# Copying the second half of each token group from input to output in DRAM with two transfers in flight

A Trainium2 kernel in raw Bass, reviewed for correctness before it was run.

## The reference

~~~python
import numpy as np
import jax
import jax.numpy as jnp
def _softmax(x, axis=-1):
    return jax.nn.softmax(x, axis=axis)
def _gelu(x):
    return jax.nn.gelu(x, approximate=True)
def _silu(x):
    return jax.nn.silu(x)
def _sigmoid(x):
    return jax.nn.sigmoid(x)
def _layernorm(x, axis=-1, eps=1e-05):
    m = jnp.mean(x, axis=axis, keepdims=True)
    v = jnp.var(x, axis=axis, keepdims=True)
    return (x - m) / jnp.sqrt(v + eps)
def _scatter_add(tgt, idx, src, axis=0):
    return tgt.at[idx].add(src)
def _segment_sum(src, seg, n):
    return jax.ops.segment_sum(src, seg, n)
kernel_name = 'mk_adaln_ffn_d1_seqx_r4_611d1b'
def setup_inputs(seed: int=0):
    np.random.seed(seed)
    _w = jnp.asarray
    def _rec_inputs():
        import jax
        import jax.numpy as jnp
        _rk = jax.random.key(seed)
        x = -7.109e-05 + 0.9999 * jax.random.normal(jax.random.fold_in(_rk, 1), (64, 64, 1024), jnp.float32)
        _lenS = 64 - jax.random.randint(jax.random.fold_in(_rk, 7), (64,), 0, max(1, 64 // 4) + 1, jnp.int32)
        _lenS2 = 64 - jax.random.randint(jax.random.fold_in(_rk, 8), (64,), 0, max(1, 64 // 4) + 1, jnp.int32)
        itok_B_0_15 = jax.random.randint(jax.random.fold_in(_rk, 11), (64,), 0, 16, jnp.int32)
        return (x, itok_B_0_15)
    x, itok_B_0_15 = _rec_inputs()
    def _L0_cond_setup():
        import jax, jax.numpy as jnp
        import numpy as np
        NUM_CONDITIONS = 16
        IN_CH = 64
        OUT_CH = 64
        B = 64
        T = 1024
        key = jax.random.key(seed)
        k_x, k_w, k_c = jax.random.split(key, 3)
        x = jax.random.normal(k_x, (B, IN_CH, T), dtype=jnp.float32)
        bound = float(np.sqrt(6.0 / IN_CH))
        weights = jax.random.uniform(k_w, (NUM_CONDITIONS, IN_CH, OUT_CH), dtype=jnp.float32, minval=-bound, maxval=bound)
        condition = jax.random.randint(k_c, (B,), 0, NUM_CONDITIONS, dtype=jnp.int64)
        return {'x': x, 'weights': weights, 'condition': condition}
    _L0_cond_all = _L0_cond_setup()
    _L0_cond_in = {k: v for k, v in _L0_cond_all.items() if k in ('weights',)}
    del _L0_cond_all
    def _L0_ffn_setup():
        import jax, jax.numpy as jnp
        import numpy as np
        TOP_K = 2
        key = jax.random.key(seed)
        k0, k1, k2 = jax.random.split(key, 3)
        B, S, D, H, E = (4, 512, 1024, 1024, 8)
        sc = 1.0 / np.sqrt(D).astype(np.float32)
        x = jax.random.normal(k0, (B, S, D), dtype=jnp.float32)
        W_gate = jax.random.normal(k1, (D, E), dtype=jnp.float32) * sc
        b_gate = jnp.zeros((E,), dtype=jnp.float32)
        W_e = jax.random.normal(k2, (E, D, H), dtype=jnp.float32) * sc
        b_e = jnp.zeros((E, H), dtype=jnp.float32)
        return {'x': x, 'W_gate': W_gate, 'b_gate': b_gate, 'W_e': W_e, 'b_e': b_e}
    _L0_ffn_all = _L0_ffn_setup()
    _L0_ffn_in = {k: v for k, v in _L0_ffn_all.items() if k in ('W_gate', 'b_gate', 'W_e', 'b_e')}
    del _L0_ffn_all
    return {'x': x, 'itok_B_0_15': itok_B_0_15, 'L0_cond_weights': _L0_cond_in['weights'], 'L0_ffn_W_gate': _L0_ffn_in['W_gate'], 'L0_ffn_b_gate': _L0_ffn_in['b_gate'], 'L0_ffn_W_e': _L0_ffn_in['W_e'], 'L0_ffn_b_e': _L0_ffn_in['b_e']}
def reference(x, itok_B_0_15, L0_cond_weights, L0_ffn_W_gate, L0_ffn_b_gate, L0_ffn_W_e, L0_ffn_b_e):
    import jax
    import jax.numpy as jnp
    def _L0_cond_ref(x, weights, condition):
        import jax, jax.numpy as jnp
        import numpy as np
        NUM_CONDITIONS = 16
        IN_CH = 64
        OUT_CH = 64
        B = 64
        T = 1024
        W = weights[condition]
        return jnp.einsum('bct,bcd->bdt', x, W)
    def _L0_ffn_ref(x, W_gate, b_gate, W_e, b_e):
        import jax, jax.numpy as jnp
        import numpy as np
        TOP_K = 2
        logits = x @ W_gate + b_gate
        _, top_idx = jax.lax.top_k(logits, TOP_K)
        y_all = jax.nn.relu(jnp.einsum('bsd,edh->bseh', x, W_e) + b_e)
        y = jnp.take_along_axis(y_all, top_idx[..., None], axis=2)
        return y.mean(axis=2)
    x = x + _L0_ffn_ref(_L0_cond_ref(x, L0_cond_weights, itok_B_0_15), L0_ffn_W_gate, L0_ffn_b_gate, L0_ffn_W_e, L0_ffn_b_e)
    return x
_drawn_inputs = setup_inputs
def setup_inputs(seed=0):
    import zlib
    import numpy as np
    out = dict(_drawn_inputs(seed))
    spreads = {'L0_ffn_b_gate': (0.0, 0.1), 'L0_ffn_b_e': (0.0, 0.1)}
    factors = {}
    for name, (base, spread) in spreads.items():
        noise = np.random.default_rng([zlib.crc32(name.encode()), seed]).standard_normal(out[name].shape)
        drawn = base * np.exp(spread * noise) if base else spread * noise
        out[name] = jnp.asarray(drawn.astype(out[name].dtype))
    for name, factor in factors.items():
        out[name] = (out[name] * factor).astype(out[name].dtype)
    return out
~~~

## The kernel before

This version passed the check below.

~~~python
from contextlib import ExitStack
import numpy as np
import concourse.bass as bass
from concourse import mybir
from concourse.alu_op_type import AluOpType as ALU
P = 128
F32, F32R, BF16 = mybir.dt.float32, mybir.dt.float32r, mybir.dt.bfloat16
I32, U32 = mybir.dt.int32, mybir.dt.uint32
ACTF = mybir.ActivationFunctionType
AX = mybir.AxisListType
BANK = 512
class Chain:
    def __init__(self, eng, sem):
        self.eng, self.sem, self.base, self.n = eng, sem, 0, 0
    def turn(self, base):
        self.base, self.n = base, 0
    def __call__(self, ins):
        self.n += 1
        ins.then_inc(self.sem, 1)
        self.eng.wait_ge(self.sem, self.base + self.n)
def build(nc, x, itok, cond_w, gate_w, gate_b, exp_w, exp_b, out, y_dram, table):
    B, C, D = x.shape
    NCOND = cond_w.shape[0]
    E, _, H = exp_w.shape
    TOK = B * C
    PAIR = P // C
    KD = D // P
    NH = H // BANK
    NTILE = TOK // P
    G = 4
    NG = NTILE // G
    STORED = 2
    TPE = TOK // P
    NT = 2 * TOK // P + E - 1
    NL = NT + 2
    COLS = E * TPE
    ACOLS = COLS + TPE + E
    RAW = 4
    HALF = RAW * H
    SURE = 2 * TOK // P
    x_rows = x.rearrange("b c t -> (b c) t")
    w_rows = exp_w.rearrange("e (k p) h -> (e k p) h", p=P)
    with ExitStack() as both:
        def sb(ctx, name, shape, dt=F32):
            return ctx.enter_context(nc.sbuf_tensor(name, shape, dt))
        def pb(ctx, name, shape, dt=F32):
            return ctx.enter_context(nc.psum_tensor(name, shape, dt))
        def sem(name):
            return both.enter_context(nc.semaphore(name))
        w_hi = sb(both, "w_hi", [P, 4 * HALF], F32R)
        w_lo = sb(both, "w_lo", [P, 4 * HALF], F32R)
        raw = sb(both, "raw", [P, RAW, H])
        rows = sb(both, "rows", [P, G, D])
        idx_g = sb(both, "idx_g", [P, 2], U32)
        ident = sb(both, "ident", [P, P])
        idx_all = sb(both, "idx_all", [P, ACOLS], U32)
        tile_e = sb(both, "tile_e", [1, NL], I32)
        tile_s = sb(both, "tile_s", [1, NL], I32)
        tiles_n = sb(both, "tiles_n", [1, 1], I32)
        tile_c = sb(both, "tile_c", [1, NL], I32)
        s_raw = [sem(f"s_raw{i}") for i in range(RAW)]
        s_dve = sem("s_dve")
        s_hi = sem("s_hi")
        s_split = sem("s_split")
        s_yg = [sem(f"s_yg{i}") for i in range(2)]
        s_ixg = sem("s_ixg")
        s_copy = sem("s_copy")
        s_sp = sem("s_sp")
        s_step = sem("s_step")
        def load_chunk(sp, row, k):
            sp.dma_start(raw[:, k % RAW, :], w_rows[bass.ds(row, P), :]).then_inc(s_raw[k % RAW], 16)
        def split_hi(act, h):
            for k in range(RAW):
                at = (h % 4) * HALF + k * H
                act.wait_ge(s_raw[k], h * 16 + 16)
                nc.scalar.copy(w_hi[:, bass.ds(at, H)], raw[:, k, :]).then_inc(s_hi, 1)
        def split_lo(dve, h):
            for k in range(RAW):
                at = (h % 4) * HALF + k * H
                dve.wait_ge(s_raw[k], h * 16 + 16)
                dve.wait_ge(s_hi, h * RAW + (k + 1))
                nc.vector.tensor_tensor(w_lo[:, bass.ds(at, H)], raw[:, k, :], w_hi[:, bass.ds(at, H)],
                                        ALU.subtract).then_inc(s_split, 1)
        def gather(pool, t, slot):
            c = pool.value_load(tile_c[0:1, bass.ds(t, 1)], min_val=0, max_val=ACOLS - 1)
            nc.gpsimd.tensor_copy(idx_g[:, slot:slot + 1], idx_all[:, bass.ds(c, 1)]).then_inc(s_ixg, 1)
            pool.wait_ge(s_ixg, t + 1)
            pool.sem_inc(s_step, 1)
            pool.indirect_dma_start(
                out=rows[:, slot, :], out_offset=None, in_=y_dram,
                in_offset=bass.IndirectOffsetOnAxis(ap=idx_g[:, slot:slot + 1], axis=0)
            ).then_inc(s_yg[slot], 16)
        with ExitStack() as ph:
            xs = rows
            ys = sb(ph, "ys", [P, G, D])
            bd = sb(ph, "bd", [P, G, P])
            cw = sb(ph, "cw", [P, NCOND, C])
            cond = sb(ph, "cond", [1, B], I32)
            wg = sb(ph, "wg", [P, KD, E])
            wg2 = sb(ph, "wg2", [P, KD, 2 * E], F32R)
            stack = sb(ph, "stack", [2 * E, E])
            LT = sb(ph, "LT", [2 * E, G * P])
            gb = sb(ph, "gb", [P, E])
            zero = raw[:, 0, :]
            warm = sb(ph, "warm", [1, 2])
            spare = raw[:, 1, 0:COLS].bitcast(U32)
            before = sb(ph, "before", [P, P], BF16)
            ones = sb(ph, "ones", [P, P], BF16)
            ones_f = sb(ph, "ones_f", [P, P])
            rev_i = sb(ph, "rev_i", [P, E], I32)
            rev = sb(ph, "rev", [P, E])
            it_i = sb(ph, "it_i", [1, NL], I32)
            it_f = sb(ph, "it_f", [1, NL])
            toks = sb(ph, "toks", [P, 2, G], U32)
            L = sb(ph, "L", [P, G, E])
            L2 = sb(ph, "L2", [P, G, E])
            eq = sb(ph, "eq", [P, G, E])
            top = sb(ph, "top", [P, G])
            w12 = sb(ph, "w12", [P, 2, G])
            oh = sb(ph, "oh", [P, 2, G, E])
            mask = sb(ph, "mask", [P, G, E], BF16)
            seen = sb(ph, "seen", [P, G + 1, E], BF16)
            picked = sb(ph, "picked", [P, 2, G, E])
            rank_f = sb(ph, "rank_f", [P, 2, G])
            rank = sb(ph, "rank", [P, 2, G], I32)
            rank_tile = sb(ph, "rank_tile", [P, 2, G], I32)
            rank_row = sb(ph, "rank_row", [P, 2, G], I32)
            col = sb(ph, "col", [P, 2, G])
            adr = sb(ph, "adr", [P, 2, 2, G], U32)
            cnt_f = sb(ph, "cnt_f", [1, E])
            cnt_i = sb(ph, "cnt_i", [1, E], I32)
            ntile_i = sb(ph, "ntile_i", [1, E], I32)
            ntile = sb(ph, "ntile", [1, E])
            base = sb(ph, "base", [1, E + 1])
            jump = sb(ph, "jump", [1, E])
            lists = cw[0:1, :, :].rearrange("p n c -> p (n c)")
            ge, gej = (lists[:, i * NL * (E - 1):(i + 1) * NL * (E - 1)].rearrange("p (t e) -> p t e", e=E - 1)
                       for i in range(2))
            sums = sb(ph, "sums", [1, 2, NL])
            halves = sb(ph, "halves", [1, NL])
            psY = [pb(ph, f"psY{i}", [P, D]) for i in range(2)]
            psT = pb(ph, "psT", [P, KD, P])
            psG = pb(ph, "psG", [P, BANK])
            psR = pb(ph, "psR", [P, BANK])
            ranks_at, sums_at = slice(0, G * E), slice(2 * G * E, 3 * G * E)
            def turned(w, g, s=None):
                at = w[:, bass.ds((g % 2) * (G * D) + 2 * HALF, G * D)].rearrange("p (k c) -> p k c", k=KD)
                return at if s is None else at[:, :, s * P:(s + 1) * P]
            s_xin = [sem(f"s_xin{i}") for i in range(G)]
            s_xout = [sem(f"s_xout{i}") for i in range(G)]
            s_yout = [sem(f"s_yout{i}") for i in range(G)]
            s_cw = sem("s_cw")
            s_gw = sem("s_gw")
            s_spare = sem("s_spare")
            s_const = sem("s_const")
            s_clr = sem("s_clr")
            s_bd0 = sem("s_bd0")
            s_bd = sem("s_bd")
            s_y = sem("s_y")
            s_yc = sem("s_yc")
            s_t = sem("s_t")
            s_thi = sem("s_thi")
            s_tc = sem("s_tc")
            s_gw2 = sem("s_gw2")
            s_g = sem("s_g")
            s_LT = sem("s_LT")
            s_u = sem("s_u")
            s_L = sem("s_L")
            s_mask = sem("s_mask")
            s_rank = sem("s_rank")
            s_rr = sem("s_rr")
            s_adr = sem("s_adr")
            s_sc = [sem(f"s_sc{i}") for i in range(2)]
            s_scd = sem("s_scd")
            s_tok = sem("s_tok")
            s_cnt = sem("s_cnt")
            s_list = sem("s_list")
            s_tab = sem("s_tab")
            with nc.Block() as block:
                @block.sync
                def _(sp):
                    def load(row, s):
                        sp.dma_start(xs[:, s, :], x_rows[bass.ds(row, P), :]).then_inc(s_xin[s], 16)
                    sp.dma_start(cond[:, :], itok).then_inc(s_cw, 16)
                    for i in range(PAIR):
                        sp.dma_start(cw[C * i:C * (i + 1), :, :],
                                     cond_w.rearrange("n c d -> c n d")).then_inc(s_cw, 16)
                    for s in range(G):
                        load(s * P, s)
                        if s == 0:
                            sp.dma_start(wg[:, :, :], gate_w.rearrange("(k p) e -> p k e", p=P)).then_inc(s_gw, 16)
                            sp.dma_start(gb[:, :], gate_b.partition_broadcast(P)).then_inc(s_gw, 16)
                    def turn(g):
                        for s in range(G + 2):
                            if s < STORED:
                                sp.wait_ge(s_xin[s], g * 16 + 16)
                                sp.dma_start(out[bass.ds((g * G + s) * P, P), :], xs[:, s, :]).then_inc(s_xout[s], 16)
                            r = s - 2
                            if r >= 0:
                                sp.wait_ge(s_y, (g * G + r + 1) + G)
                                if r < STORED:
                                    sp.wait_ge(s_xout[r], g * 16 + 16)
                                sp.sem_inc(s_sp, 1)
                                load(((g + 1) * G + r) * P, r)
                    with sp.Fori(0, NG - 1, 1) as g:
                        turn(g)
                    for s in range(STORED):
                        sp.wait_ge(s_xin[s], NG * 16)
                        sp.dma_start(out[((NG - 1) * G + s) * P:((NG - 1) * G + s + 1) * P, :],
                                     xs[:, s, :]).then_inc(s_xout[s], 16)
                    sp.wait_ge(s_spare, 48)
                    for k in range(RAW):
                        load_chunk(sp, k * P, k)
                    with sp.Fori(0, NG, 1) as i:
                        at = i * (G * P) + STORED * P
                        rest = (G - STORED) * P
                        sp.dma_start(out[bass.ds(at, rest), :], x_rows[bass.ds(at, rest), :]).then_inc(s_copy, 16)
                        sp.wait_ge(s_copy, i * 16 + 16)
                        sp.sem_inc(s_sp, 1)
                    for k in range(RAW, KD):
                        sp.wait_ge(s_split, k - RAW + 1)
                        load_chunk(sp, k * P, k)
                    for s in range(STORED):
                        sp.wait_ge(s_xout[s], 16 * NG)
                @block.gpsimd
                def _(pool):
                    own = Chain(pool, s_clr)
                    own(nc.gpsimd.memset(ident[:, :], 0.0))
                    nc.gpsimd.memset(ones[:, :], 1.0)
                    own(nc.gpsimd.memset(ones_f[:, :], 1.0))
                    nc.gpsimd.affine_select(out=ident[:, :], in_=ident[:, :], compare_op=ALU.not_equal, fill=1.0,
                                            base=0, pattern=[[-1, P]], channel_multiplier=1)
                    own(nc.gpsimd.affine_select(out=before[:, :], in_=ones_f[:, :], compare_op=ALU.is_gt, fill=0.0,
                                                base=0, pattern=[[1, P]], channel_multiplier=-1))
                    nc.gpsimd.iota(rev_i[:, :], pattern=[[-1, E]], base=E, channel_multiplier=0)
                    own(nc.gpsimd.iota(it_i[:, :], pattern=[[1, NL]], base=0, channel_multiplier=0))
                    pool.sem_inc(s_const, 1)
                    nc.gpsimd.iota(toks[:, :, :], pattern=[[G * P, 2], [P, G]], base=0, channel_multiplier=1)
                    nc.gpsimd.iota(spare, pattern=[[0, COLS]], base=TOK, channel_multiplier=1)
                    nc.gpsimd.iota(idx_all[:, :], pattern=[[0, ACOLS]], base=TOK, channel_multiplier=1)
                    own(nc.gpsimd.memset(zero, 0.0))
                    pool.sem_inc(s_scd, 2)
                    pool.dma_start(table.rearrange("(p c) o -> p (c o)", p=P), spare).then_inc(s_spare, 16)
                    pool.dma_start(y_dram[TOK:TOK + P, :], zero).then_inc(s_spare, 16)
                    pool.dma_start(out[TOK:TOK + P, :], zero).then_inc(s_spare, 16)
                    pool.wait_ge(s_spare, 48)
                    LAND = 16 * 2 * G
                    def turn(g, p, pairs):
                        pool.wait_ge(s_adr, g + 1)
                        pool.sem_inc(s_step, 1)
                        for r in range(2):
                            for s in range(G):
                                pool.indirect_dma_start(
                                    out=table, out_offset=bass.IndirectOffsetOnAxis(ap=adr[:, p, r, s:s + 1], axis=0),
                                    in_=toks[:, p, s:s + 1], in_offset=None).then_inc(s_sc[p], 16)
                        if pairs is not None:
                            pool.wait_ge(s_sc[1 - p], pairs * LAND)
                            pool.sem_inc(s_scd, 1)
                            nc.gpsimd.tensor_scalar(toks[:, 1 - p, :], toks[:, 1 - p, :], 2 * G * P, None,
                                                    ALU.add).then_inc(s_tok, 1)
                            pool.wait_ge(s_tok, g)
                    turn(0, 0, None)
                    turn(1, 1, 1)
                    with pool.Fori(1, NG // 2, 1) as i:
                        turn(i * 2, 0, i)
                        turn(i * 2 + 1, 1, i + 1)
                    pool.wait_ge(s_sc[1], NG // 2 * LAND)
                    pool.dma_start(idx_all[:, 0:COLS], table.rearrange("(p c) o -> p (c o)", p=P)).then_inc(s_tab, 16)
                    pool.wait_ge(s_tab, 16)
                    pool.wait_ge(s_list, 1)
                    pool.wait_ge(s_y, NTILE + G)
                    for s in range(G):
                        if s < STORED:
                            pool.wait_ge(s_xout[s], 16 * NG)
                        pool.wait_ge(s_yout[s], 16 * NG)
                    for t in range(2):
                        gather(pool, t, t)
                @block.tensor
                def _(pe):
                    pe.sem_inc(s_y, G)
                    pe.sem_inc(s_g, 2)
                    def product(g, s):
                        n = g * G + s
                        pe.wait_ge(s_xin[s], g * 16 + 16)
                        pe.wait_ge(s_bd, (n + 1) * PAIR)
                        pe.wait_ge(s_yc, n + 1)
                        for h in range(D // BANK):
                            last = nc.tensor.matmul(psY[s % 2][:, h * BANK:(h + 1) * BANK], bd[:, s, :],
                                                    xs[:, s, h * BANK:(h + 1) * BANK], start=True, stop=True)
                        last.then_inc(s_y, 1)
                    def transposes(g, s):
                        n = g * G + s
                        pe.wait_ge(s_yc, n + 3)
                        for k in range(KD):
                            if k % (KD // 2) == 0:
                                pe.wait_ge(s_tc, n * 2 + (k // (KD // 2) + 1))
                            last = nc.tensor.transpose(psT[:, k, :], ys[:, s, k * P:(k + 1) * P], ident[:, :])
                            if k % (KD // 2) == KD // 2 - 1:
                                last.then_inc(s_t, 1)
                    def gate(g, part):
                        if part == 0:
                            pe.wait_ge(s_LT, g + 1)
                            pe.wait_ge(s_tc, (g * G + G + 1) * 2)
                        for k in range(part * (KD // 2), (part + 1) * (KD // 2)):
                            nc.tensor.matmul(psG[0:2 * E, :], wg2[:, k, :], turned(w_hi, g)[:, k, :],
                                             start=(k == 0), stop=False, skip_group_check=True)
                            last = nc.tensor.matmul(psG[0:E, :], wg2[:, k, 0:E], turned(w_lo, g)[:, k, :],
                                                    start=False, stop=(k == KD - 1), skip_group_check=True)
                        if part == 1:
                            last.then_inc(s_g, 1)
                    def unstack(g):
                        pe.wait_ge(s_LT, g + 2)
                        pe.wait_ge(s_rr, g + 1)
                        for s in range(G):
                            at = sums_at.start + s * E
                            last = nc.tensor.matmul(psR[:, at:at + E], LT[:, s * P:(s + 1) * P], stack[:, :],
                                                    start=True, stop=True)
                        last.then_inc(s_u, 1)
                    def ranks(g):
                        pe.wait_ge(s_mask, g + 1)
                        nc.tensor.matmul(psR[:, ranks_at], before[:, :], mask[:, :, :].rearrange("p g e -> p (g e)"),
                                         start=True, stop=False)
                        nc.tensor.matmul(psR[:, ranks_at], ones[:, :],
                                         seen[:, 0:G, :].rearrange("p g e -> p (g e)"),
                                         start=False, stop=True).then_inc(s_rank, 1)
                    def turn(g, first=False, second=False, last=False):
                        for s in range(G):
                            if not (last and s >= G - 2):
                                product(g + (s + 2) // G, (s + 2) % G)
                            if not (last and s == G - 1):
                                transposes(g + (s + 1) // G, (s + 1) % G)
                            if s in (0, 1) and not first:
                                gate(g - 1, s)
                            if s == 0 and not (first or second):
                                ranks(g - 2)
                            if s == 2 and not first:
                                unstack(g - 1)
                    product(0, 0)
                    product(0, 1)
                    pe.wait_ge(s_const, 1)
                    transposes(0, 0)
                    pe.wait_ge(s_gw2, 1)
                    turn(0, first=True)
                    turn(1, second=True)
                    with pe.Fori(2, NG - 1, 1) as g:
                        turn(g)
                    turn(NG - 1, last=True)
                    gate(NG - 1, 0)
                    gate(NG - 1, 1)
                    ranks(NG - 2)
                    unstack(NG - 1)
                    ranks(NG - 1)
                    nc.tensor.matmul(psG[:, 0:E], ones[:, :], seen[:, G, :], start=True, stop=True).then_inc(s_cnt, 1)
                @block.scalar
                def _(act):
                    act.sem_inc(s_yc, 2)
                    act.sem_inc(s_LT, 1)
                    act.wait_ge(s_bd0, 1)
                    nc.scalar.activation(warm[:, :], warm[:, :], ACTF.Relu)
                    act.wait_ge(s_cw, 16 * (PAIR + 1))
                    act.wait_ge(s_bd0, 2)
                    regs = [act.alloc_register(f"cond{i}") for i in range(G * PAIR)]
                    def conditions(g):
                        act.load(regs, cond[0:1, bass.ds(g * (G * PAIR), G * PAIR)])
                    def diagonal(s):
                        for i in range(PAIR):
                            c = act.snap(regs[s * PAIR + i], min_val=0, max_val=NCOND - 1)
                            rows = slice(C * i, C * (i + 1))
                            nc.scalar.copy(bd[rows, s, C * i:C * (i + 1)],
                                           cw[rows, bass.ds(c, 1), :].rearrange("p o c -> p (o c)")).then_inc(s_bd, 1)
                    def high(g, s):
                        n = g * G + s
                        act.wait_ge(s_g, g + 1)
                        for b in range(2):
                            act.wait_ge(s_t, n * 2 + (b + 1))
                            ks = slice(b * (KD // 2), (b + 1) * (KD // 2))
                            nc.scalar.copy(turned(w_hi, g, s)[:, ks, :], psT[:, ks, :]).then_inc(s_thi, 1)
                    def logits_out(g):
                        act.wait_ge(s_g, g + 3)
                        nc.scalar.copy(LT[:, :], psG[0:2 * E, :]).then_inc(s_LT, 1)
                    def turn(g, first=False, last=False):
                        if not last:
                            conditions(g + 1)
                        for s in range(G):
                            n = g * G + s
                            act.wait_ge(s_y, n + 1 + G)
                            if not first:
                                act.wait_ge(s_yout[s], g * 16)
                            nc.scalar.copy(ys[:, s, :], psY[s % 2][:, :]).then_inc(s_yc, 1)
                            if not (first and s == 0):
                                high(g - (s == 0), (s - 1) % G)
                            act.wait_ge(s_yc, n + 3)
                            act.dma_start(y_dram[bass.ds(n * P, P), :], ys[:, s, :]).then_inc(s_yout[s], 16)
                            if s == G - 1 and not first:
                                logits_out(g - 1)
                            if not last:
                                diagonal(s)
                    conditions(0)
                    for s in range(G):
                        diagonal(s)
                    turn(0, first=True)
                    with act.Fori(1, NG - 1, 1) as g:
                        turn(g)
                    turn(NG - 1, last=True)
                    high(NG - 1, G - 1)
                    logits_out(NG - 1)
                    for h in range(2):
                        split_hi(act, h)
                    for s in range(G):
                        act.wait_ge(s_yout[s], 16 * NG)
                @block.vector
                def _(dve):
                    own = Chain(dve, s_dve)
                    V = nc.vector
                    V.memset(warm[:, :], 0.0).then_inc(s_bd0, 1)
                    V.memset(bd[:, :, :], 0.0).then_inc(s_bd0, 1)
                    dve.sem_inc(s_tc, 2)
                    dve.sem_inc(s_rr, 1)
                    own(V.memset(seen[:, :, :], 0.0))
                    dve.wait_ge(s_const, 1)
                    V.tensor_copy(it_f[:, :], it_i[:, :])
                    own(V.tensor_copy(rev[:, :], rev_i[:, :]))
                    dve.wait_ge(s_gw, 32)
                    GE = [P, G, E]
                    revb = rev[:, :].unsqueeze(1).to_broadcast(GE)
                    own(V.tensor_copy(wg2[:, :, 0:E], wg[:, :, :]))
                    own(V.tensor_tensor(wg2[:, :, E:2 * E], wg[:, :, :], wg2[:, :, 0:E], ALU.subtract))
                    own(V.tensor_tensor(stack[:, :], ident[0:2 * E, 0:E], ident[0:2 * E, E:2 * E], ALU.add))
                    dve.sem_inc(s_gw2, 1)
                    def low(g, s):
                        n = g * G + s
                        dve.wait_ge(s_g, g + 1)
                        for b in range(2):
                            ks = slice(b * (KD // 2), (b + 1) * (KD // 2))
                            dve.wait_ge(s_thi, n * 2 + (b + 1))
                            V.tensor_tensor(turned(w_lo, g, s)[:, ks, :], psT[:, ks, :],
                                            turned(w_hi, g, s)[:, ks, :], ALU.subtract).then_inc(s_tc, 1)
                    def logits(g):
                        dve.wait_ge(s_u, g + 1)
                        V.tensor_tensor(L[:, :, :], psR[:, sums_at].rearrange("p (g e) -> p g e", e=E),
                                        gb[:, :].unsqueeze(1).to_broadcast(GE), ALU.add).then_inc(s_L, 1)
                    def choose(g, r):
                        if r == 0:
                            dve.wait_ge(s_L, g + 1)
                        src = (L, L2)[r]
                        own(V.tensor_reduce(top[:, :], src[:, :, :], AX.X, ALU.max))
                        own(V.tensor_tensor(eq[:, :, :], src[:, :, :],
                                            top[:, :].unsqueeze(2).to_broadcast(GE), ALU.is_ge))
                        own(V.tensor_tensor(eq[:, :, :], eq[:, :, :], revb, ALU.mult))
                        own(V.tensor_reduce(w12[:, r, :], eq[:, :, :], AX.X, ALU.max))
                        own(V.tensor_tensor(oh[:, r, :, :], w12[:, r, :].unsqueeze(2).to_broadcast(GE), revb,
                                            ALU.is_equal))
                        if r == 0:
                            own(V.scalar_tensor_tensor(L2[:, :, :], oh[:, 0, :, :], -3.0e38, L[:, :, :],
                                                       ALU.mult, ALU.add))
                    def masks():
                        own(V.tensor_tensor(mask[:, :, :], oh[:, 0, :, :], oh[:, 1, :, :], ALU.add))
                        own(V.tensor_copy(seen[:, 0, :], seen[:, G, :]))
                        for s in range(G):
                            own(V.tensor_tensor(seen[:, s + 1, :], seen[:, s, :], mask[:, s, :], ALU.add))
                        dve.sem_inc(s_mask, 1)
                    def slots(g):
                        dve.wait_ge(s_rank, g + 1)
                        own(V.tensor_tensor(picked[:, :, :, :], oh[:, :, :, :],
                                            psR[:, ranks_at].rearrange("p (g e) -> p g e", e=E).unsqueeze(1)
                                            .to_broadcast([P, 2, G, E]), ALU.mult))
                        dve.sem_inc(s_rr, 1)
                        own(V.tensor_reduce(rank_f[:, :, :], picked[:, :, :, :], AX.X, ALU.add))
                        own(V.tensor_copy(rank[:, :, :], rank_f[:, :, :]))
                        V.tensor_scalar(rank_tile[:, :, :], rank[:, :, :], 7, None, ALU.logical_shift_right)
                        V.tensor_scalar(rank_row[:, :, :], rank[:, :, :], P - 1, None, ALU.bitwise_and)
                        own(V.tensor_scalar(col[:, :, :], w12[:, :, :], -TPE, E * TPE, ALU.mult, ALU.add))
                        own(V.tensor_tensor(col[:, :, :], col[:, :, :], rank_tile[:, :, :], ALU.add))
                        dve.wait_ge(s_scd, g + 1)
                        own(V.scalar_tensor_tensor(adr[:, bass.ds(g % 2, 1), :, :].rearrange("p o r s -> p (o r) s"),
                                                   rank_row[:, :, :], COLS, col[:, :, :],
                                                   ALU.mult, ALU.add))
                        dve.sem_inc(s_adr, 1)
                    def turn(g, second=False, last=False):
                        low(g, 1)
                        if not second:
                            slots(g - 2)
                        low(g, 2)
                        low(g, 3)
                        logits(g - 1)
                        choose(g - 1, 0)
                        if not last:
                            low(g + 1, 0)
                        choose(g - 1, 1)
                        masks()
                        if last:
                            slots(g - 1)
                    for s in range(G + 1):
                        low(s // G, s % G)
                    turn(1, second=True)
                    start = own.n
                    STEPS = 11 + 2 + G + 6
                    with dve.Fori(2, NG - 1, 1) as g:
                        own.turn((g - 2) * STEPS + start)
                        turn(g)
                        assert own.n == STEPS, own.n
                    own.turn((NG - 3) * STEPS + start)
                    turn(NG - 1, last=True)
                    logits(NG - 1)
                    choose(NG - 1, 0)
                    choose(NG - 1, 1)
                    masks()
                    slots(NG - 1)
                    dve.wait_ge(s_cnt, 1)
                    own(V.tensor_scalar(cnt_f[:, :], psG[0:1, 0:E], P - 1, None, ALU.add))
                    own(V.tensor_copy(cnt_i[:, :], cnt_f[:, :]))
                    own(V.tensor_scalar(ntile_i[:, :], cnt_i[:, :], 7, None, ALU.logical_shift_right))
                    V.tensor_copy(ntile[:, :], ntile_i[:, :])
                    own(V.memset(base[:, :], 0.0))
                    for e in range(1, E + 1):
                        own(V.tensor_tensor(base[:, e:e + 1], base[:, e - 1:e], ntile[:, e - 1:e], ALU.add))
                    V.tensor_copy(tiles_n[:, :], base[:, E:E + 1])
                    own(V.tensor_scalar(jump[:, :], ntile[:, :], -1.0, TPE, ALU.mult, ALU.add))
                    SH = [1, NL, E - 1]
                    own(V.tensor_tensor(ge[:, :, :], it_f[:, :].unsqueeze(2).to_broadcast(SH),
                                        base[:, 1:E].unsqueeze(1).to_broadcast(SH), ALU.is_ge))
                    own(V.tensor_tensor(gej[:, :, :], ge[:, :, :], jump[:, 0:E - 1].unsqueeze(1).to_broadcast(SH),
                                        ALU.mult))
                    own(V.tensor_reduce(sums[:, 0, :], ge[:, :, :], AX.X, ALU.add))
                    own(V.tensor_reduce(sums[:, 1, :], gej[:, :, :], AX.X, ALU.add))
                    V.tensor_copy(tile_e[:, :], sums[:, 0, :])
                    V.tensor_tensor(tile_c[:, :], sums[:, 1, :], it_f[:, :], ALU.add)
                    own(V.tensor_scalar(halves[:, :], sums[:, 0, :], 2.0, E, ALU.add, ALU.min))
                    own(V.tensor_scalar(tile_s[:, :], halves[:, :], 2.0, None, ALU.mult))
                    dve.sem_inc(s_list, 1)
                    for h in range(2):
                        split_lo(dve, h)
        with ExitStack() as ph:
            bias = sb(ph, "bias", [P, 2 * H])
            yg = rows[:, 0:2, :]
            a_hi = sb(ph, "a_hi", [P, 2, D], F32R)
            a_lo = sb(ph, "a_lo", [P, 2, D], F32R)
            o_sb = rows[:, 2:4, :]
            idx_s = sb(ph, "idx_s", [P, 2], U32)
            psT = [pb(ph, f"psT2{i}", [P, D]) for i in range(2)]
            psO = [pb(ph, f"psO{i}", [P, H]) for i in range(2)]
            s_bias = sem("s_bias")
            s_ixs = sem("s_ixs")
            s_tr = sem("s_tr")
            s_ahi = sem("s_ahi")
            s_alo = sem("s_alo")
            s_mm = sem("s_mm")
            s_bo = sem("s_bo")
            s_out = sem("s_out")
            s_add = sem("s_add")
            def always(t, do):
                do()
            def guard(eng):
                n = eng.value_load(tiles_n[0:1, 0:1], min_val=SURE, max_val=NT)
                def there(t, do):
                    with eng.If(n > t):
                        do()
                return there
            with nc.Block() as block:
                @block.sync
                def _(sp):
                    def load_bias(e):
                        sp.wait_ge(s_split, e * KD + 1)
                        sp.sem_inc(s_sp, 1)
                        sp.dma_start(bias[:, bass.ds((e % 2) * H, H)],
                                     exp_b[bass.ds(e, 1), :].rearrange("o h -> (o h)").partition_broadcast(P)
                                     ).then_inc(s_bias, 16)
                    load_bias(0)
                    for s in range(2):
                        sp.wait_ge(s_yg[s], 16)
                    with sp.Fori(1, E, 1) as e:
                        for k in range(KD):
                            sp.wait_ge(s_split, e * KD + (k - RAW + 1))
                            sp.sem_inc(s_sp, 1)
                            load_chunk(sp, e * D + k * P, k)
                        load_bias(e)
                    sp.wait_ge(s_bias, 16 * E)
                @block.gpsimd
                def _(pool):
                    def regather(t, slot):
                        pool.wait_ge(s_tr, t - 1)
                        gather(pool, t, slot)
                    def scatter(t, slot, first=False):
                        if not first:
                            pool.wait_ge(s_add, t * 16)
                        c = pool.value_load(tile_c[0:1, bass.ds(t, 1)], min_val=0, max_val=ACOLS - 1)
                        nc.gpsimd.tensor_copy(idx_s[:, slot:slot + 1], idx_all[:, bass.ds(c, 1)]).then_inc(s_ixs, 1)
                        pool.wait_ge(s_ixs, t + 1)
                        pool.wait_ge(s_out, t + 1)
                        pool.sem_inc(s_step, 1)
                        pool.indirect_dma_start(
                            out=out, out_offset=bass.IndirectOffsetOnAxis(ap=idx_s[:, slot:slot + 1], axis=0),
                            in_=o_sb[:, slot, :], in_offset=None, compute_op=ALU.add).then_inc(s_add, 16)
                    regather(2, 0)
                    scatter(0, 0, first=True)
                    with pool.Fori(0, (SURE - 4) // 2, 1) as i:
                        for j in range(2):
                            t = i * 2 + (j + 1)
                            regather(t + 2, (j + 1) % 2)
                            scatter(t, (j + 1) % 2)
                    there = guard(pool)
                    FROM = SURE - 3
                    with pool.Fori(0, (NT - FROM) // 2, 1) as i:
                        for j in range(2):
                            t = i * 2 + (FROM + j)
                            there(t + 2, lambda: regather(t + 2, (FROM + j) % 2))
                            there(t, lambda: scatter(t, (FROM + j) % 2))
                    pool.wait_ge(s_add, pool.value_load(tiles_n[0:1, 0:1], min_val=SURE, max_val=NT) * 16)
                def split_to(eng, reg, target, body):
                    with eng.While(lambda: eng.snap(reg) < target):
                        body(eng, eng.snap(reg))
                        eng.reg_add(reg, reg, 1)
                def tiles(eng, name, parts, finish, body):
                    reg = eng.alloc_register(name)
                    eng.reg_mov(reg, 2)
                    def needed(v):
                        e = eng.value_load(tile_e[0:1, bass.ds(v, 1)], min_val=0, max_val=E - 1)
                        split_to(eng, reg, eng.snap(e * 2 + 2), body)
                    def ahead(v):
                        t = eng.value_load(tile_s[0:1, bass.ds(v, 1)], min_val=0, max_val=2 * E)
                        with eng.If(eng.snap(reg) < t):
                            body(eng, eng.snap(reg))
                            eng.reg_add(reg, reg, 1)
                    parts(0, 0)
                    ahead(0)
                    def step(v, s, run, first=False):
                        run(v, lambda: parts(v, s))
                        run(v - 1, lambda: (needed(v - 1), finish(v - 1, (s + 1) % 2, first)))
                        run(v, lambda: ahead(v))
                    step(1, 1, always, first=True)
                    step(2, 0, always, first=True)
                    with eng.Fori(0, (SURE - 4) // 2, 1) as i:
                        for j in range(2):
                            step(i * 2 + (3 + j), (1 + j) % 2, always)
                    there = guard(eng)
                    FROM = SURE - 1
                    with eng.Fori(0, (NT - FROM) // 2, 1) as i:
                        for j in range(2):
                            step(i * 2 + (FROM + j), (FROM + j) % 2, there)
                    there(NT - 1, lambda: (needed(NT - 1), finish(NT - 1, (NT - 1) % 2, False)))
                    split_to(eng, reg, 2 * E, body)
                @block.tensor
                def _(pe):
                    pe.sem_inc(s_mm, 2)
                    def transposes(t, s):
                        pe.wait_ge(s_yg[s], (t // 2) * 16 + 16)
                        pe.wait_ge(s_alo, t + 1)
                        for k in range(KD):
                            last = nc.tensor.transpose(psT[s][:, k * P:(k + 1) * P], yg[:, s, k * P:(k + 1) * P],
                                                       ident[:, :])
                        last.then_inc(s_tr, 1)
                    def products(t, s):
                        e = pe.value_load(tile_e[0:1, bass.ds(t, 1)], min_val=0, max_val=E - 1)
                        slot = pe.snap((e % 2) * (2 * HALF))
                        pe.wait_ge(s_alo, t + 3)
                        pe.wait_ge(s_split, (e + 1) * KD)
                        pe.wait_ge(s_bo, t + 1)
                        for k in range(KD):
                            for a, ws in ((a_hi, (w_hi, w_lo)), (a_lo, (w_hi,))):
                                for w in ws:
                                    for h in range(NH):
                                        last = nc.tensor.matmul(
                                            psO[s][:, h * BANK:(h + 1) * BANK], a[:, s, k * P:(k + 1) * P],
                                            w[:, bass.ds(slot + (k * H + h * BANK), BANK)],
                                            start=(k == 0 and a is a_hi and w is w_hi),
                                            stop=(k == KD - 1 and a is a_lo))
                        last.then_inc(s_mm, 1)
                    def step(t, s, run):
                        run(t + 1, lambda: transposes(t + 1, (s + 1) % 2))
                        run(t, lambda: products(t, s))
                    transposes(0, 0)
                    with pe.Fori(0, (SURE - 2) // 2, 1) as i:
                        for j in range(2):
                            step(i * 2 + j, j, always)
                    there = guard(pe)
                    FROM = SURE - 2
                    with pe.Fori(0, (NT - 1 - FROM) // 2, 1) as i:
                        for j in range(2):
                            step(i * 2 + (FROM + j), (FROM + j) % 2, there)
                    there(NT - 1, lambda: products(NT - 1, (NT - 1) % 2))
                @block.scalar
                def _(act):
                    def parts(t, s):
                        act.wait_ge(s_tr, t + 1)
                        act.wait_ge(s_mm, t + 1)
                        nc.scalar.copy(a_hi[:, s, :], psT[s][:, :]).then_inc(s_ahi, 1)
                    def finish(t, s, first):
                        act.wait_ge(s_bo, t + 3)
                        nc.scalar.activation(o_sb[:, s, :], o_sb[:, s, :], ACTF.Relu, scale=0.5).then_inc(s_out, 1)
                    tiles(act, "split_a", parts, finish, split_hi)
                @block.vector
                def _(dve):
                    dve.sem_inc(s_alo, 2)
                    dve.sem_inc(s_bo, 2)
                    def parts(t, s):
                        dve.wait_ge(s_ahi, t + 1)
                        dve.wait_ge(s_mm, t + 1)
                        nc.vector.tensor_tensor(a_lo[:, s, :], psT[s][:, :], a_hi[:, s, :],
                                                ALU.subtract).then_inc(s_alo, 1)
                    def finish(t, s, first):
                        e = dve.value_load(tile_e[0:1, bass.ds(t, 1)], min_val=0, max_val=E - 1)
                        dve.wait_ge(s_bias, e * 16 + 16)
                        dve.wait_ge(s_mm, t + 3)
                        if not first:
                            dve.wait_ge(s_add, (t - 1) * 16)
                        nc.vector.tensor_tensor(o_sb[:, s, :], psO[s][:, :], bias[:, bass.ds((e % 2) * H, H)],
                                                ALU.add).then_inc(s_bo, 1)
                    tiles(dve, "split_v", parts, finish, split_lo)
_INS = ["x", "itok_B_0_15", "L0_cond_weights", "L0_ffn_W_gate", "L0_ffn_b_gate", "L0_ffn_W_e", "L0_ffn_b_e"]
def kernel(**inputs):
    import numpy as _np
    import concourse.bacc as _bacc
    from concourse import mybir as _mybir
    from concourse.bass_utils import run_bass_kernel_spmd as _run
    nc = _bacc.Bacc("TRN2", target_bir_lowering=False, num_devices=1)
    arrays, aps = {}, []
    for name in _INS:
        a = _np.ascontiguousarray(inputs[name])
        if name == "itok_B_0_15":
            a = a.reshape(1, -1)
        arrays[f"in_{name}"] = a
        aps.append(nc.dram_tensor(f"in_{name}", a.shape, _mybir.dt.from_np(a.dtype), kind="ExternalInput").ap())
    batches, channels, features = arrays["in_x"].shape
    experts = arrays["in_L0_ffn_W_e"].shape[0]
    tokens = batches * channels
    out = nc.dram_tensor("out", (tokens + P, features), F32, kind="ExternalOutput").ap()
    y_dram = nc.dram_tensor("y_rows", (tokens + P, features), F32).ap()
    table = nc.dram_tensor("slot_table", (experts * tokens, 1), U32).ap()
    build(nc, *aps, out, y_dram, table)
    r = _run(nc, [arrays], core_ids=[0])
    return r.results[0]["out"][:tokens].reshape(batches, channels, features)
~~~

## The change

The residual rows that do not go through the SBUF store path are copied from `x_rows` to `out` by DRAM-to-DRAM transfers on the sync queue. The earlier loop waited for each 1 MiB transfer before it issued the next, so every transfer paid its full completion latency. The new code keeps two transfers in flight, each slot with its own semaphore `s_copy[j]`. Two copies are issued first, a loop waits for a slot and reuses it, and both slots are drained before the remaining weight chunks load.

~~~diff
--- before.py
+++ after.py
@@ -63,9 +63,9 @@
         s_hi = sem("s_hi")
         s_split = sem("s_split")
         s_yg = [sem(f"s_yg{i}") for i in range(2)]
         s_ixg = sem("s_ixg")
-        s_copy = sem("s_copy")
+        s_copy = [sem(f"s_copy{i}") for i in range(2)]
         s_sp = sem("s_sp")
         s_step = sem("s_step")
         def load_chunk(sp, row, k):
             sp.dma_start(raw[:, k % RAW, :], w_rows[bass.ds(row, P), :]).then_inc(s_raw[k % RAW], 16)
@@ -210,14 +210,21 @@
                                      xs[:, s, :]).then_inc(s_xout[s], 16)
                     sp.wait_ge(s_spare, 48)
                     for k in range(RAW):
                         load_chunk(sp, k * P, k)
-                    with sp.Fori(0, NG, 1) as i:
-                        at = i * (G * P) + STORED * P
+                    def copy_rest(i, j):
                         rest = (G - STORED) * P
-                        sp.dma_start(out[bass.ds(at, rest), :], x_rows[bass.ds(at, rest), :]).then_inc(s_copy, 16)
-                        sp.wait_ge(s_copy, i * 16 + 16)
-                        sp.sem_inc(s_sp, 1)
+                        at = bass.ds(i * (G * P) + STORED * P, rest)
+                        sp.dma_start(out[at, :], x_rows[at, :]).then_inc(s_copy[j], 16)
+                    copy_rest(0, 0)
+                    copy_rest(1, 1)
+                    with sp.Fori(1, NG // 2, 1) as i:
+                        for j in range(2):
+                            sp.wait_ge(s_copy[j], i * 16)
+                            sp.sem_inc(s_sp, 1)
+                            copy_rest(i * 2 + j, j)
+                    for j in range(2):
+                        sp.wait_ge(s_copy[j], NG // 2 * 16)
                     for k in range(RAW, KD):
                         sp.wait_ge(s_split, k - RAW + 1)
                         load_chunk(sp, k * P, k)
                     for s in range(STORED):
~~~

## The check

The check is the build for the chip, then a run in the instruction-level simulator with its race detector on. The run must end, and the outputs must be finite and agree with the reference within bounds. The ways it can end:

A. it passes
B. a data race: two accesses to the same memory (SBUF, PSUM or DRAM) that nothing orders, a PSUM bank conflict among them
C. a semaphore race: a wait that different increments can meet, or an increment or clear that is not ordered with a wait and can change what the wait sees
D. deadlock or hang: instructions wait on each other for ever, whether the build finds the cycle, the simulator stops, or the run times out
E. NaN or inf turns up in an output or on the way
F. wrong values: finite, but they differ from the reference by more than the check allows
G. a read of memory that was never written or still holds another tile's data, or an access out of bounds
H. the build refuses the kernel: no space, an operand or instruction that the hardware rules do not allow, or a check of the builder such as low-precision accumulation
I. the chip stops the program with an error

## The review, before the run

Sizes: `TOK` = 4096, `P` = 128, `G` = 4, `NG` = 8, `STORED` = 2. Each copy moves 256 rows of 1024 fp32. Only the sync engine's tail of the first block changes.

**Row coverage.** `copy_rest(i, j)` uses `bass.ds(i * (G * P) + STORED * P, rest)`, which is rows 512i+256 to 512i+511. The two leading calls do groups 0 and 1. The loop `sp.Fori(1, NG // 2, 1)` runs i = 1, 2, 3 with `copy_rest(i * 2 + j, j)`, so it does groups 2 to 7. All eight groups are copied once. The last one ends at 7·512+512 = 4096, the end of `x_rows` and inside `out`, which has 4224 rows.

**Semaphore counts.** Slot j receives one increment of 16 before the loop and one per trip, so it ends at 64.
- On trip i the slot has had exactly i increments issued when `sp.wait_ge(s_copy[j], i * 16)` is reached. The values are 16, 32 and 48.
- The final wait is `NG // 2 * 16` = 64, which can be met and needs all four transfers.
- Each slot has at most one transfer in flight, because its next copy follows the wait for its previous one. No partial increments of a later DMA can satisfy an earlier wait. The Trainium skill, "DMA: Bandwidth & Descriptors", warns of that hazard for two DMAs sharing one semaphore, and the split into two semaphores avoids it.

**Writes to `out`.** The two transfers in flight write different groups, so their rows are disjoint.
- The stores from `xs` write the first 256 rows of each group. The last two may still be in flight here, but they never overlap the copied rows.
- The pool's zero write goes to rows `TOK` onward.
- The phase-two scatter, with `compute_op=ALU.add`, is the only later access to the copied rows. The sync engine drains both slots before it leaves the block, so the block boundary orders all eight copies before any scatter, as in the earlier version.
- The source `x_rows` is only read.

**Order within the sync stream.** The sequence wait, `sp.sem_inc(s_sp, 1)`, dynamic DMA is the same one that `load_bias` and the loop in `turn` use. A loop body ending in a DMA also has a precedent, since `turn` ends in `load`. After the loop, the two drain waits and `s_split` precede a static `load_chunk`.

**Deadlock.** The copies wait only on their own semaphores. The first four weight chunks are issued before the copies, so `split_hi` and `split_lo` for h = 0 can begin without them. Chunks 4 to 7 still wait on `s_split`. Nothing else names `s_copy`, and `s_sp` has no waiter, so its changed total does not matter.

**Builder limits.** One semaphore is added to roughly sixty, against the 256 on the core, of which some are reserved. The peeled calls give `bass.ds` plain integers, as `load(s * P, s)` already does. The expression `i * 2 + j` times a constant is affine, like those in the pool's loop. One slice object now indexes both `out` and `x_rows`; earlier, two were built from the same expression. No SBUF or PSUM allocation changes.

**Chunk buffers.** `raw` is still loaded after `sp.wait_ge(s_spare, 48)`, which covers the reads of `zero` and `spare`. Its reuse is still ordered by `s_split`. Faster copies can only bring the second load batch forward, and that wait holds it.

**Numerics.** The copies are byte moves without a cast. Results do not change.

**Least trusted place:** the drain and reuse of `s_copy[j]` around the register-valued wait. The trip-by-trip count above closes it. What remains is builder treatment of the shared slice object or of the three waits before a DMA, and neither looks unusual.

Chances: A 95%, B 1.5%, C 1%, D 0.5%, E 0.2%, F 0.5%, G 0.3%, H 0.8%, I 0.2%.

Forecast: A

## The result

The version passed the check.

## An earlier try

An earlier version of this change failed with a semaphore race:

~~~text
SemaphoreRace: SP (I-175) waits for semaphore $110 s_copy >= 16, which can be met by SP (I-157) (incremented it to 16) and also by SP (I-171) (incremented it to 32): on hardware the wait may pass after either.
~~~

From that version to this one:

~~~diff
--- before.py
+++ after.py
@@ -64,7 +64,7 @@
         s_split = sem("s_split")
         s_yg = [sem(f"s_yg{i}") for i in range(2)]
         s_ixg = sem("s_ixg")
-        s_copy = sem("s_copy")
+        s_copy = [sem(f"s_copy{i}") for i in range(2)]
         s_sp = sem("s_sp")
         s_step = sem("s_step")
         def load_chunk(sp, row, k):
@@ -211,16 +211,19 @@
                     sp.wait_ge(s_spare, 48)
                     for k in range(RAW):
                         load_chunk(sp, k * P, k)
-                    def copy_rest(i):
+                    def copy_rest(i, j):
                         rest = (G - STORED) * P
                         at = bass.ds(i * (G * P) + STORED * P, rest)
-                        sp.dma_start(out[at, :], x_rows[at, :]).then_inc(s_copy, 16)
-                    copy_rest(0)
-                    with sp.Fori(1, NG, 1) as i:
-                        copy_rest(i)
-                        sp.wait_ge(s_copy, i * 16)
-                        sp.sem_inc(s_sp, 1)
-                    sp.wait_ge(s_copy, NG * 16)
+                        sp.dma_start(out[at, :], x_rows[at, :]).then_inc(s_copy[j], 16)
+                    copy_rest(0, 0)
+                    copy_rest(1, 1)
+                    with sp.Fori(1, NG // 2, 1) as i:
+                        for j in range(2):
+                            sp.wait_ge(s_copy[j], i * 16)
+                            sp.sem_inc(s_sp, 1)
+                            copy_rest(i * 2 + j, j)
+                    for j in range(2):
+                        sp.wait_ge(s_copy[j], NG // 2 * 16)
                     for k in range(RAW, KD):
                         sp.wait_ge(s_split, k - RAW + 1)
                         load_chunk(sp, k * P, k)
~~~

## Why

Only the tail of the sync engine's stream in the first block changes, so the questions are how the counts meet the waits and which rows are touched.

**Counts per slot.** `copy_rest(0, 0)` and `copy_rest(1, 1)` put one transfer on each semaphore. In `sp.Fori(1, NG // 2, 1)`, with `NG` = 8, i takes 1, 2 and 3. At `sp.wait_ge(s_copy[j], i * 16)` slot j has had exactly i transfers issued, so the thresholds 16, 32 and 48 each need every transfer issued so far on that slot. Only then does `copy_rest(i * 2 + j, j)` add the next one. Both slots end at 64, which `sp.wait_ge(s_copy[j], NG // 2 * 16)` asks for.

**The earlier try decides this point.** It also kept two transfers in flight, but on a single `s_copy`. It issued `copy_rest(i)` and then waited for `i * 16`. The reported threshold of 16 belongs to i = 1, when copies 0 and 1 had both been issued. The tool says the wait "can be met by SP (I-157) (incremented it to 16) and also by SP (I-171) (incremented it to 32)".

No rows collided there: the copies are disjoint and the last wait, `NG * 16`, needed all of them. What failed was a wait with two possible meanings. Separate semaphores, with the wait placed before the reissue, remove it. Moving `copy_rest(i * 2 + j, j)` above its wait would put two transfers on one slot again (not run). A threshold of `(i + 1) * 16` would ask for a transfer not yet issued, and the sync engine would wait for ever (not run).

**Rows.** `bass.ds(i * (G * P) + STORED * P, rest)` covers rows 512i+256 to 512i+511. The peeled calls take groups 0 and 1, and the trips take 2 to 7. An odd `NG` would leave the last group uncopied, since `NG // 2` rounds down (not run); here it is 8. The stores from `xs` write the other 256 rows of each group, and the pool's zero rows start at `TOK`.

**Copies against the scatter.** The accumulating scatter in the second block writes the same rows of `out`. Besides the change of block, a semaphore chain orders them:
- The sync engine issues chunks 4 to 7 only after the two drain waits.
- `split_lo` for h = 1 needs those chunks through `s_raw`, and brings `s_split` to 8.
- `products` waits for `(e + 1) * KD`, which is at least 8.
- `s_mm`, `s_bo` and `s_out` then lead to the scatter.

Moving the drain below the chunk loads would break that chain. A second one would remain: `load_bias` follows in the sync stream, and the vector engine's `finish` waits on `s_bias` (not run).

**What is not settled.** No timing is shown, so the gain from two transfers in flight is unknown. No run leaves out the drain, so whether the block boundary alone would order the last two copies before the scatter is open.

## On a chip

The Trainium skill, "DMA: Bandwidth & Descriptors", says that a transfer's increment arrives as separate contributions from up to 16 engines, and one transfer per semaphore at a time, as in the code, keeps the full count meaningful under that rule. No chip run and no timing is shown, so chip behaviour and speed remain open.

## The review in hindsight

The forecast of A was right. The deciding step was the count per slot: "On trip i the slot has had exactly i increments issued", together with "Each slot has at most one transfer in flight". It also named the hazard of two DMAs sharing a semaphore, which is what stopped the earlier try.

One argument was weaker than the code allows. For the scatter, the review relied on "the block boundary orders all eight copies before any scatter" and quoted no line for it. The code offers a chain that can be checked line by line: the drain waits come before chunks 4 to 7, and `pe.wait_ge(s_split, (e + 1) * KD)` cannot pass until those chunks are split. Following it would have closed that place without relying on the boundary.

## What to carry to other kernels

When a loop of DMAs is deepened to keep several in flight, count how many transfers on the waited semaphore have been issued when each wait is reached. If that number exceeds what the threshold asks for and nothing orders those transfers, the wait can be met by more than one increment, and the race detector can refuse it even when no data collides, as it did in the earlier try. Give each in-flight slot its own semaphore, wait on it before reissuing, and check that the peeled calls and the trips together cover every block and that the final waits drain every slot.
